# Column totals stopped at two partial sums and finished by accumulating matmuls, with the mask fuse split into a scale and an add over more columns

A Trainium2 kernel in raw Bass, reviewed for correctness before it was run.

## The reference

~~~python
import numpy as np
import jax
import jax.numpy as jnp
def _softmax(x, axis=-1):
    return jax.nn.softmax(x, axis=axis)
def _gelu(x):
    return jax.nn.gelu(x, approximate=True)
def _silu(x):
    return jax.nn.silu(x)
def _sigmoid(x):
    return jax.nn.sigmoid(x)
def _layernorm(x, axis=-1, eps=1e-05):
    m = jnp.mean(x, axis=axis, keepdims=True)
    v = jnp.var(x, axis=axis, keepdims=True)
    return (x - m) / jnp.sqrt(v + eps)
def _scatter_add(tgt, idx, src, axis=0):
    return tgt.at[idx].add(src)
def _segment_sum(src, seg, n):
    return jax.ops.segment_sum(src, seg, n)
kernel_name = 'mk_adj_preln_d1_adj_r2_474416'
def setup_inputs(seed: int=0):
    np.random.seed(seed)
    _w = jnp.asarray
    def _rec_inputs():
        import jax
        import jax.numpy as jnp
        _gk = jax.random.key(seed)
        x = -9.806e-05 + 1 * jax.random.normal(jax.random.fold_in(_gk, 1), (4096, 64), jnp.float32)
        _a = jax.random.bernoulli(jax.random.fold_in(_gk, 2), 0.00390625, (4096, 4096))
        _af = _a.astype(jnp.float32)
        adj = _af
        return (x, adj)
    x, adj = _rec_inputs()
    def _L0_gnn_setup():
        import jax, jax.numpy as jnp
        import numpy as np
        N, D_IN, D_OUT = (4096, 64, 64)
        MAX_NEIGH = 100
        DECAY = 0.5
        key = jax.random.key(seed)
        k1, k2, k3, k4 = jax.random.split(key, 4)
        stdv = 1.0 / np.sqrt(D_OUT)
        inputs = {'input': jax.random.normal(k1, (N, D_IN), dtype=jnp.float32), 'adj': jax.random.randint(k2, (N, N), 0, 2).astype(jnp.float32), 'weight': jax.random.uniform(k3, (D_IN, D_OUT), minval=-stdv, maxval=stdv, dtype=jnp.float32), 'bias': jax.random.uniform(k4, (D_OUT,), minval=-stdv, maxval=stdv, dtype=jnp.float32)}
        return inputs
    _L0_gnn_all = _L0_gnn_setup()
    _L0_gnn_in = {k: v for k, v in _L0_gnn_all.items() if k in ('weight', 'bias')}
    del _L0_gnn_all
    return {'x': x, 'adj': adj, 'L0_gnn_weight': _L0_gnn_in['weight'], 'L0_gnn_bias': _L0_gnn_in['bias']}
def reference(x, adj, L0_gnn_weight, L0_gnn_bias):
    import jax
    import jax.numpy as jnp
    def _L0_gnn_ref(input, adj, weight, bias):
        import jax, jax.numpy as jnp
        import numpy as np
        N, D_IN, D_OUT = (4096, 64, 64)
        MAX_NEIGH = 100
        DECAY = 0.5
        support = input @ weight
        mask = (adj != 0).astype(support.dtype)
        rank = jnp.cumsum(mask, axis=1)
        deg = rank[:, -1:]
        k = jnp.minimum(deg, float(MAX_NEIGH))
        pos = rank - (deg - k)
        w = mask * jnp.where(pos > 0, DECAY ** (k - pos), 0.0)
        out = w @ support + bias
        return out
    h = jnp.maximum(_layernorm(x, axis=-1), 0.0)
    x = x + _L0_gnn_ref(h, adj, L0_gnn_weight, L0_gnn_bias)
    return x
_drawn_inputs = setup_inputs
def setup_inputs(seed=0):
    import zlib
    import numpy as np
    out = dict(_drawn_inputs(seed))
    spreads = {}
    factors = {}
    for name, (base, spread) in spreads.items():
        noise = np.random.default_rng([zlib.crc32(name.encode()), seed]).standard_normal(out[name].shape)
        drawn = base * np.exp(spread * noise) if base else spread * noise
        out[name] = jnp.asarray(drawn.astype(out[name].dtype))
    for name, factor in factors.items():
        out[name] = (out[name] * factor).astype(out[name].dtype)
    return out
~~~

## The kernel before

This version passed the check below.

~~~python
import concourse.bass as bass
from concourse import mybir
from contextlib import ExitStack
def gnn_decay_kernel(nc, x, adj, weight, bias, out):
    fp32 = mybir.dt.float32
    bf16 = mybir.dt.bfloat16
    i16 = mybir.dt.int16
    ALU = mybir.AluOpType
    ACT = mybir.ActivationFunctionType
    AX = mybir.AxisListType
    N, D = x.shape
    P = 128
    T = N // P
    NT = N // P
    GT = 4
    NG = NT // GT
    NC = GT
    LAG = T // 2
    AHEAD = 3
    MAX_NEIGH = 100
    STEP = 128.0
    OWN = 128 * STEP
    FUSED = (2, 7)
    SCALE = 2.0 ** (127 - MAX_NEIGH)
    EPS = 1e-5
    LEVELS = T.bit_length() - 1
    RND = 4
    RT = T // RND
    ROUNDS = range(RND - 1, -1, -1)
    adj_t = adj.rearrange("(q n) j -> n q j", n=NT)
    out_p = out.rearrange("(q m k) d -> m q k d", m=NT // 2, k=2)
    ctx = ExitStack()
    with ctx:
        def sb(name, shape, dt):
            return ctx.enter_context(nc.sbuf_tensor(name, shape, dt))
        def pb(name, shape, dt):
            return ctx.enter_context(nc.psum_tensor(name, shape, dt))
        def sem(name):
            return ctx.enter_context(nc.semaphore(name))
        adj_f = sb("adj_f", [P, GT, N], fp32)
        masks = sb("masks", [P, 2, GT, N], bf16)
        part_sums = [sb(f"part_sums{l}", [P, 2 * P, T >> (l + 1)], bf16) for l in range(LEVELS - 1)]
        totals = sb("totals", [P, 2, GT, P], bf16)
        totals_t = sb("totals_t", [P, 2, GT, P], bf16)
        w_t = sb("w_t", [P, NC, 2, P], bf16)
        support = sb("support", [P, T, 3, D], bf16)
        bias_b = sb("bias_b", [P, D], fp32)
        sum_a = sb("sum_a", [P, 2, D], fp32)
        sum_b = sb("sum_b", [P, 2, D], fp32)
        x_sb = sb("x_sb", [P, T, D], fp32)
        xb = x_sb
        cen = sb("cen", [P, T, D], fp32)
        h = cen
        h_t = sb("h_t", [P, T // 2, P], fp32)
        rest = sb("rest", [P, T, D], fp32)
        sq = rest
        row_sum = sb("row_sum", [P, T], fp32)
        mean = sb("mean", [P, T], fp32)
        sq_sum = sb("sq_sum", [P, T], fp32)
        var_eps = sb("var_eps", [P, T], fp32)
        std, rough, newton_a, newton_b = (sb(n, [P, T], fp32) for n in ("std", "rough", "newton_a", "newton_b"))
        rstd = sb("rstd", [P, T], fp32)
        w2 = sb("w2", [P, P], fp32)
        ident_f = sb("ident_f", [P, P], fp32)
        ident = sb("ident", [P, P], bf16)
        diag_past = sb("diag_past", [P, P], bf16)
        behind = sb("behind", [P, P], bf16)
        ones = sb("ones", [P, P], bf16)
        offset = sb("offset", [P, P], bf16)
        chain = [pb(f"chain{c}", [P, 512], fp32) for c in range(NC)]
        acc = pb("acc", [P, 2, 2, 512], fp32)
        def support_ps(n):
            return (chain[2], chain[3], acc[:, 1, 0, :], acc[:, 1, 1, :])[n]
        x_loaded = sem("x_loaded")
        bias_loaded = sem("bias_loaded")
        weight_loaded = sem("weight_loaded")
        adj_loaded = [sem(f"adj_loaded{k}") for k in range(GT)]
        zeroed = sem("zeroed")
        w2_zeroed = sem("w2_zeroed")
        consts_ready = sem("consts_ready")
        ln_step = sem("ln_step")
        sum_ready = sem("sum_ready")
        mean_ready = sem("mean_ready")
        cen_ready = sem("cen_ready")
        sq_ready = sem("sq_ready")
        std_ready = sem("std_ready")
        h_ready = sem("h_ready")
        h_turned = sem("h_turned")
        h_t_ready = sem("h_t_ready")
        support_ps_ready = sem("support_ps_ready")
        high_ready = sem("high_ready")
        rest_ready = sem("rest_ready")
        low_ready = sem("low_ready")
        middle_ready = sem("middle_ready")
        mask_ready = sem("mask_ready")
        halved = sem("halved")
        fused = sem("fused")
        totals_ready = sem("totals_ready")
        totals_turned = sem("totals_turned")
        totals_t_ready = sem("totals_t_ready")
        chain_ready = [sem(f"chain_ready{c}") for c in range(NC)]
        w_ready = [sem(f"w_ready{c}") for c in range(NC)]
        pair_ready = sem("pair_ready")
        low_added = sem("low_added")
        middle_added = sem("middle_added")
        xb_ready = sem("xb_ready")
        rows_done = sem("rows_done")
        stored = sem("stored")
        block = ctx.enter_context(nc.Block())
        @block.sync
        def _(sp):
            sp.dma_start(x_sb[:, :, :], x.rearrange("(p t) d -> p t d", t=T)).then_inc(x_loaded, 16)
            for k in range(GT):
                sp.dma_start(adj_f[:, k, :], adj_t[k]).then_inc(adj_loaded[k], 16)
            with sp.Fori(1, NG) as g:
                for k in range(GT):
                    sp.wait_ge(mask_ready, GT * g + (k + 1 - GT))
                    sp.dma_start(adj_f[:, k, :], adj_t[GT * g + k]).then_inc(adj_loaded[k], 16)
            with sp.Fori(0, 2 * NG) as q:
                sp.wait_ge(rows_done, q + 1)
                sp.dma_start(out_p[q], xb[:, bass.ds(2 * q, 2), :]).then_inc(stored, 16)
            sp.wait_ge(stored, 16 * 2 * NG)
        @block.gpsimd
        def _(pool):
            nc.gpsimd.memset(w2[:, :], 0.0).then_inc(w2_zeroed, 1)
            nc.gpsimd.memset(ident_f[:, :], 0.0).then_inc(zeroed, 1)
            nc.gpsimd.memset(ident[:, :], 0.0).then_inc(zeroed, 1)
            nc.gpsimd.memset(diag_past[:, :], 0.0).then_inc(zeroed, 1)
            nc.gpsimd.memset(behind[:, :], -STEP / OWN).then_inc(zeroed, 1)
            nc.gpsimd.memset(ones[:, :], 1.0).then_inc(consts_ready, 1)
            nc.gpsimd.memset(offset[:, :], -(OWN - MAX_NEIGH * STEP) / P).then_inc(consts_ready, 1)
            pool.wait_ge(zeroed, 4)
            for m, value in ((ident_f, 1.0), (ident, 1.0), (diag_past, -(OWN + STEP) / OWN)):
                nc.gpsimd.affine_select(out=m[:, :], in_=m[:, :], compare_op=ALU.not_equal, fill=value, base=0,
                                        pattern=[[-1, P]], channel_multiplier=1).then_inc(consts_ready, 1)
            nc.gpsimd.affine_select(out=behind[:, :], in_=behind[:, :], compare_op=ALU.is_gt, fill=0.0, base=0,
                                    pattern=[[-1, P]], channel_multiplier=1).then_inc(consts_ready, 1)
            pool.wait_ge(mean_ready, 1)
            nc.gpsimd.tensor_tensor(cen[:, :, :], x_sb[:, :, :], mean[:, :].unsqueeze(2).to_broadcast([P, T, D]),
                                    ALU.subtract).then_inc(cen_ready, 1)
            pool.wait_ge(ln_step, 7)
            pool.wait_ge(cen_ready, 1)
            for r in ROUNDS:
                ts = slice(r * RT, (r + 1) * RT)
                nc.gpsimd.tensor_tensor(h[:, ts, :], cen[:, ts, :],
                                        rstd[:, ts].unsqueeze(2).to_broadcast([P, RT, D]),
                                        ALU.mult).then_inc(h_ready, 1)
            for n, r in enumerate(ROUNDS):
                ts = slice(r * RT, (r + 1) * RT)
                if n:
                    pool.wait_ge(rest_ready, n + 1)
                    nc.gpsimd.tensor_copy(support[:, ts, 1, :], rest[:, ts, :]).then_inc(middle_ready, 1)
                pool.wait_ge(middle_ready, n + 1)
                nc.gpsimd.tensor_tensor(support[:, ts, 2, :], rest[:, ts, :], support[:, ts, 1, :],
                                        ALU.subtract).then_inc(low_ready, 1)
            pool.wait_ge(bias_loaded, 16)
            nc.gpsimd.tensor_tensor(xb[:, :, :], x_sb[:, :, :],
                                    bias_b[:, :].unsqueeze(1).to_broadcast([P, NT, D]),
                                    ALU.add).then_inc(xb_ready, 1)
        @block.scalar
        def _(act):
            act.wait_ge(w2_zeroed, 1)
            act.dma_start(w2[0:D, 0:D], weight).then_inc(weight_loaded, 16)
            act.dma_start(w2[D:2 * D, D:2 * D], weight).then_inc(weight_loaded, 16)
            act.dma_start(bias_b[:, :], bias.rearrange("(a d) -> a d", a=1).to_broadcast([P, D]))\
               .then_inc(bias_loaded, 16)
            act.wait_ge(cen_ready, 1)
            nc.scalar.activation(sq[:, :, :], cen[:, :, :], ACT.Square).then_inc(sq_ready, 1)
            act.wait_ge(ln_step, 2)
            nc.scalar.activation(std[:, :], var_eps[:, :], ACT.Sqrt).then_inc(std_ready, 1)
            def turn_h(n):
                r = ROUNDS[n]
                act.wait_ge(h_turned, n + 1)
                nc.scalar.activation(h_t[:, 4 * r:4 * r + 4, :],
                                     acc[:, 1, n % 2, :].rearrange("p (a b) -> p a b", a=4),
                                     ACT.Relu).then_inc(h_t_ready, 1)
            def high_part(n):
                r = ROUNDS[n]
                act.wait_ge(support_ps_ready, n + 1)
                nc.scalar.activation(support[:, r * RT:(r + 1) * RT, 0, :],
                                     support_ps(n).rearrange("p (t d) -> p t d", d=D),
                                     ACT.Copy, scale=SCALE).then_inc(high_ready, 1)
            def middle_part(n):
                ts = slice(ROUNDS[n] * RT, (ROUNDS[n] + 1) * RT)
                act.wait_ge(rest_ready, n + 1)
                nc.scalar.activation(support[:, ts, 1, :], rest[:, ts, :], ACT.Copy).then_inc(middle_ready, 1)
            def turn_out(v, i):
                b, p = i // 2 % 2, i % 2
                act.wait_ge(totals_turned, 4 * v + (i + 1))
                nc.scalar.activation(totals_t[:, b, 2 * p:2 * p + 2, :],
                                     acc[:, b, p, 6 * D:6 * D + P].bitcast(bf16).rearrange("p (k i) -> p k i", k=2),
                                     ACT.Copy).then_inc(totals_t_ready, 1)
            def weigh(c, n, slot):
                act.wait_ge(chain_ready[c], n + 1)
                nc.scalar.activation(w_t[:, c, slot, :].bitcast(i16), chain[c][:, :P],
                                     ACT.Relu).then_inc(w_ready[c], 1)
            def phase(v, i, first, last):
                for n in range(LAG):
                    if n == LAG - AHEAD + 1 and i + 1 < 2 * NG:
                        turn_out(v, i + 1)
                    for c in range(NC):
                        m = LAG * (i - c // 2) + n
                        if not (first and c >= 2) and not (last and c < 2):
                            weigh(c, 4 * LAG * v + m, m % 2)
            for n in range(RND):
                turn_h(n)
                if n:
                    high_part(n - 1)
            middle_part(0)
            turn_out(0, 0)
            high_part(RND - 1)
            phase(0, 0, True, False)
            for i in (1, 2, 3):
                phase(0, i, False, False)
            with act.Fori(0, NG // 2 - 2) as v:
                for i in (4, 5, 6, 7):
                    phase(v, i, False, False)
            for i in range(2 * NG - 4, 2 * NG + 1):
                phase(0, i, False, i == 2 * NG)
        @block.vector
        def _(dve):
            dve.wait_ge(x_loaded, 16)
            nc.vector.reduce_sum(row_sum[:, :], x_sb[:, :, :], AX.X).then_inc(sum_ready, 1)
            dve.wait_ge(sum_ready, 1)
            nc.vector.tensor_scalar(mean[:, :], row_sum[:, :], 1.0 / D, None, ALU.mult).then_inc(mean_ready, 1)
            def mask(v, i, h2):
                b, k, g = i // 2 % 2, i % 2 * 2 + h2, i // 2
                dve.wait_ge(adj_loaded[k], 32 * v + 16 * (g + 1))
                if g >= 2:
                    dve.wait_ge(chain_ready[k], 2 * T * v + T * (g - 1))
                nc.vector.tensor_scalar(masks[:, b, k, :], adj_f[:, k, :], 0.0, OWN,
                                        ALU.not_equal, ALU.mult).then_inc(mask_ready, 1)
            def tiles(i):
                b, p = i // 2 % 2, i % 2
                return masks[:, b, 2 * p:2 * p + 2, :].rearrange("q k (p t) -> q (k p) t", t=T)
            def halve(v, i, l):
                b, p = i // 2 % 2, i % 2
                half = T >> (l + 1)
                if l:
                    dve.wait_ge(halved, 4 * (LEVELS - 1) * v + ((LEVELS - 1) * i + l))
                    src = part_sums[l - 1]
                else:
                    dve.wait_ge(mask_ready, 8 * v + 2 * (i + 1))
                    src = tiles(i)
                if half == 1 and i >= 4:
                    dve.wait_ge(rows_done, 4 * v + (i - 3))
                if half > 1:
                    nc.vector.tensor_tensor(part_sums[l][:, :, :], src[:, :, 0:half], src[:, :, half:2 * half],
                                            ALU.add).then_inc(halved, 1)
                else:
                    nc.vector.tensor_tensor(totals[:, b, 2 * p:2 * p + 2, :].rearrange("q k p -> q (k p)"),
                                            src[:, :, 0], src[:, :, 1], ALU.add).then_inc(totals_ready, 1)
            def fuse(i, steps):
                m = tiles(i)
                nc.vector.scalar_tensor_tensor(out=m[:, :, 0:steps], in0=m[:, :, 1:steps + 1],
                                               scalar=-(OWN + STEP) / OWN, in1=m[:, :, 0:steps], op0=ALU.mult,
                                               op1=ALU.add).then_inc(fused, 1)
            def combine(v, i, part):
                b, p = i // 2 % 2, i % 2
                ps = acc[:, b, p, 0:6 * D].rearrange("q (k s d) -> q k s d", k=2, s=3)
                rows = xb[:, bass.ds(8 * v + 2 * i, 2), :]
                if part == 0:
                    dve.wait_ge(pair_ready, 4 * v + (i + 1))
                    nc.vector.tensor_tensor(sum_a[:, :, :], ps[:, :, 2, :], rows, ALU.add).then_inc(low_added, 1)
                if part == 1:
                    dve.wait_ge(low_added, 4 * v + (i + 1))
                    nc.vector.tensor_tensor(sum_b[:, :, :], ps[:, :, 1, :], sum_a[:, :, :],
                                            ALU.add).then_inc(middle_added, 1)
                if part == 2:
                    dve.wait_ge(middle_added, 4 * v + (i + 1))
                    nc.vector.tensor_tensor(rows, ps[:, :, 0, :], sum_b[:, :, :], ALU.add).then_inc(rows_done, 1)
            def rest_part(n):
                ts = slice(ROUNDS[n] * RT, (ROUNDS[n] + 1) * RT)
                dve.wait_ge(high_ready, n + 1)
                nc.vector.scalar_tensor_tensor(
                    out=rest[:, ts, :], in0=support_ps(n).rearrange("p (t d) -> p t d", d=D), scalar=SCALE,
                    in1=support[:, ts, 0, :], op0=ALU.mult, op1=ALU.subtract).then_inc(rest_ready, 1)
            def rstd_rows():
                dve.wait_ge(sq_ready, 1)
                nc.vector.reduce_sum(sq_sum[:, :], sq[:, :, :], AX.X).then_inc(ln_step, 1)
                dve.wait_ge(ln_step, 1)
                nc.vector.tensor_scalar(var_eps[:, :], sq_sum[:, :], 1.0 / D, EPS, ALU.mult, ALU.add)\
                    .then_inc(ln_step, 1)
                dve.wait_ge(std_ready, 1)
                nc.vector.reciprocal(rough[:, :], std[:, :]).then_inc(ln_step, 1)
                dve.wait_ge(ln_step, 3)
                nc.vector.tensor_tensor(newton_a[:, :], rough[:, :], rough[:, :], ALU.mult).then_inc(ln_step, 1)
                dve.wait_ge(ln_step, 4)
                nc.vector.tensor_tensor(newton_b[:, :], newton_a[:, :], var_eps[:, :], ALU.mult).then_inc(ln_step, 1)
                dve.wait_ge(ln_step, 5)
                nc.vector.tensor_scalar(newton_a[:, :], newton_b[:, :], -0.5, 1.5, ALU.mult, ALU.add)\
                    .then_inc(ln_step, 1)
                dve.wait_ge(ln_step, 6)
                nc.vector.tensor_tensor(rstd[:, :], newton_a[:, :], rough[:, :], ALU.mult).then_inc(ln_step, 1)
            mask(0, 0, 0)
            rstd_rows()
            mask(0, 0, 1)
            for l in range(LEVELS):
                halve(0, 0, l)
                if l == 2:
                    rest_part(0)
            rest_part(1)
            def pair(v, i):
                mask(v, i, 0)
                mask(v, i, 1)
                for l in range(LEVELS):
                    halve(v, i, l)
                    if i >= 4 and l == 1:
                        fuse(i, FUSED[1])
                    if i >= 4 and l in (0, 2, 3):
                        combine(v, i - 4, (0, 2, 3).index(l))
            pair(0, 1)
            rest_part(2)
            rest_part(3)
            fuse(0, FUSED[0])
            fuse(1, FUSED[1])
            for i in (2, 3):
                pair(0, i)
                fuse(i, FUSED[1])
            dve.wait_ge(xb_ready, 1)
            with dve.Fori(0, NG // 2 - 1) as v:
                for i in (4, 5, 6, 7):
                    pair(v, i)
            for i in range(4):
                for part in range(3):
                    combine(NG // 2 - 1, i, part)
        @block.tensor
        def _(pe):
            pe.wait_ge(consts_ready, 5)
            def turn_h(n):
                pe.wait_ge(h_ready, n + 1)
                if n >= 2:
                    pe.wait_ge(h_t_ready, n - 1)
                for q in range(4):
                    t = ROUNDS[n] * RT + 2 * q
                    last = nc.tensor.transpose(acc[:, 1, n % 2, q * P:(q + 1) * P],
                                               h[:, t:t + 2, :].rearrange("p t d -> p (t d)"), ident_f[:, :])
                last.then_inc(h_turned, 1)
            def make_support(n):
                pe.wait_ge(h_t_ready, n + 1)
                for q in range(4):
                    last = nc.tensor.matmul(support_ps(n)[:, q * P:(q + 1) * P], h_t[:, 4 * ROUNDS[n] + q, :],
                                            w2[:, :], start=True, stop=True)
                last.then_inc(support_ps_ready, 1)
            pe.wait_ge(weight_loaded, 32)
            for n in range(RND):
                turn_h(n)
                if n:
                    make_support(n - 1)
            def turn_totals(u, j, p):
                q = 2 * j + p
                pe.wait_ge(totals_ready, 4 * u + (q + 1))
                for k in (2 * p, 2 * p + 1):
                    at = 6 * D + k % 2 * P // 2
                    last = nc.tensor.transpose(acc[:, j % 2, p, at:at + P // 2].bitcast(bf16), totals[:, j % 2, k, :],
                                               ident[:, :])
                last.then_inc(totals_turned, 1)
            def columns(b, c, s):
                return masks[:, b, c, :].rearrange("q (p t) -> q p t", t=T)[:, :, T - 1 - s]
            def count(u, j, c, s):
                b = j % 2
                steps = FUSED[not (isinstance(u, int) and u == 0 and j == 0 and c < 2)]
                if s == 0:
                    pe.wait_ge(totals_t_ready, 4 * u + (2 * j + c // 2 + 1))
                if not (isinstance(u, int) and u == 0 and j == 0 and s == 0):
                    pe.wait_ge(w_ready[c], 2 * T * u + (T * j + s))
                if s == T - steps:
                    pe.wait_ge(fused, 4 * u + (2 * j + c // 2 + 1))
                if s == 0:
                    nc.tensor.matmul(chain[c][:, :P], behind[:, :], totals_t[:, b, c, :],
                                     start=True, stop=False, skip_group_check=True)
                    nc.tensor.matmul(chain[c][:, :P], offset[:, :], ones[:, :],
                                     start=False, stop=False, skip_group_check=True)
                elif s < T - steps:
                    nc.tensor.matmul(chain[c][:, :P], columns(b, c, s - 1), diag_past[:, :],
                                     start=False, stop=False, skip_group_check=True)
                nc.tensor.matmul(chain[c][:, :P], columns(b, c, s), ident[:, :],
                                 start=False, stop=True, skip_group_check=True).then_inc(chain_ready[c], 1)
            def product(b, c, s):
                at = c % 2 * 3 * D
                mm = nc.tensor.matmul(acc[:, b, c // 2, at:at + 3 * D], w_t[:, c, s % 2, :],
                                      support[:, T - 1 - s, :, :].rearrange("p s d -> p (s d)"),
                                      start=(s == 0 and c % 2 == 0), stop=(s == T - 1), skip_group_check=True)
                if s == T - 1 and c % 2:
                    mm.then_inc(pair_ready, 1)
            def beat(u, j, c, s, first):
                count(u, j, c, s)
                if s:
                    if first and c < 2 and (s - 1) % RT == 0:
                        pe.wait_ge(low_ready, (s - 1) // RT + 1)
                    product(j % 2, c, s - 1)
                elif not first:
                    product(1 - j % 2, c, T - 1)
            def group(u, j, first, after):
                for s in range(T):
                    if s == LAG - AHEAD:
                        turn_totals(u, j, 1)
                    if s == T - AHEAD and after:
                        turn_totals(u, j + 1, 0)
                    for c in (0, 1):
                        beat(u, j, c, s, first)
                    for c in (2, 3):
                        if s >= LAG:
                            beat(u, j, c, s - LAG, first)
                        elif not first:
                            beat(u, j - 1, c, s + T - LAG, False)
            turn_totals(0, 0, 0)
            make_support(RND - 1)
            group(0, 0, True, True)
            with pe.Fori(0, NG // 2 - 1) as u:
                for j in (1, 2):
                    group(u, j, False, True)
            group(0, NG - 1, False, False)
            for c in (0, 1):
                pe.wait_ge(w_ready[c], NG * T)
                product(1, c, T - 1)
            for s in range(T - LAG, T):
                for c in (2, 3):
                    beat(0, NG - 1, c, s, False)
            for c in (2, 3):
                pe.wait_ge(w_ready[c], NG * T)
                product(1, c, T - 1)
_INS = ["x", "adj", "L0_gnn_weight", "L0_gnn_bias"]
def kernel(**inputs):
    import numpy as np
    import concourse.bacc as bacc
    from concourse import mybir as mb
    from concourse.bass_utils import run_bass_kernel_spmd
    nc = bacc.Bacc("TRN2", target_bir_lowering=False, num_devices=1)
    arrays, args = {}, []
    for name in _INS:
        a = np.ascontiguousarray(inputs[name])
        arrays[f"in_{name}"] = a
        args.append(nc.dram_tensor(f"in_{name}", a.shape, mb.dt.from_np(a.dtype), kind="ExternalInput").ap())
    shape = inputs["x"].shape
    args.append(nc.dram_tensor("out_0", shape, mb.dt.float32, kind="ExternalOutput").ap())
    gnn_decay_kernel(nc, *args)
    r = run_bass_kernel_spmd(nc, [arrays], core_ids=[0])
    return r.results[0]["out_0"]
~~~

## The change

The change shortens the Vector engine's reduction tree by one level: it stops at two bf16 partial sums per tile. The TensorEngine adds and transposes them through accumulating identity matmuls into an fp32 PSUM region, and ScalarE copies that region out. The in-place fuse becomes a `tensor_scalar` into a `scaled` buffer followed by a `tensor_tensor` add, both able to use faster bf16 modes, so ten columns per tile are fused instead of seven. `AHEAD` is shortened, the combine steps are moved between the remaining levels, and the TensorEngine now waits for all six constants.

~~~diff
--- before.py
+++ after.py
@@ -13,18 +13,19 @@
     T = N // P
     NT = N // P
     GT = 4
     NG = NT // GT
-    NC = GT
+    CHAINS = GT
     LAG = T // 2
-    AHEAD = 3
+    AHEAD = 2
     MAX_NEIGH = 100
     STEP = 128.0
     OWN = 128 * STEP
-    FUSED = (2, 7)
+    FUSED = (2, 10)
     SCALE = 2.0 ** (127 - MAX_NEIGH)
     EPS = 1e-5
-    LEVELS = T.bit_length() - 1
+    SUMS = 2
+    LEVELS = (T // SUMS).bit_length() - 1
     RND = 4
     RT = T // RND
     ROUNDS = range(RND - 1, -1, -1)
     adj_t = adj.rearrange("(q n) j -> n q j", n=NT)
@@ -39,11 +40,12 @@
             return ctx.enter_context(nc.semaphore(name))
         adj_f = sb("adj_f", [P, GT, N], fp32)
         masks = sb("masks", [P, 2, GT, N], bf16)
         part_sums = [sb(f"part_sums{l}", [P, 2 * P, T >> (l + 1)], bf16) for l in range(LEVELS - 1)]
-        totals = sb("totals", [P, 2, GT, P], bf16)
+        sums = sb("sums", [P, 2, GT, P, SUMS], bf16)
         totals_t = sb("totals_t", [P, 2, GT, P], bf16)
-        w_t = sb("w_t", [P, NC, 2, P], bf16)
+        scaled = sb("scaled", [P, 2 * P, FUSED[1]], bf16)
+        w_t = sb("w_t", [P, CHAINS, 2, P], bf16)
         support = sb("support", [P, T, 3, D], bf16)
         bias_b = sb("bias_b", [P, D], fp32)
         sum_a = sb("sum_a", [P, 2, D], fp32)
         sum_b = sb("sum_b", [P, 2, D], fp32)
@@ -66,9 +68,9 @@
         diag_past = sb("diag_past", [P, P], bf16)
         behind = sb("behind", [P, P], bf16)
         ones = sb("ones", [P, P], bf16)
         offset = sb("offset", [P, P], bf16)
-        chain = [pb(f"chain{c}", [P, 512], fp32) for c in range(NC)]
+        chain = [pb(f"chain{c}", [P, 512], fp32) for c in range(CHAINS)]
         acc = pb("acc", [P, 2, 2, 512], fp32)
         def support_ps(n):
             return (chain[2], chain[3], acc[:, 1, 0, :], acc[:, 1, 1, :])[n]
         x_loaded = sem("x_loaded")
@@ -93,14 +95,15 @@
         low_ready = sem("low_ready")
         middle_ready = sem("middle_ready")
         mask_ready = sem("mask_ready")
         halved = sem("halved")
+        scaled_ready = sem("scaled_ready")
         fused = sem("fused")
-        totals_ready = sem("totals_ready")
+        sums_ready = sem("sums_ready")
         totals_turned = sem("totals_turned")
         totals_t_ready = sem("totals_t_ready")
-        chain_ready = [sem(f"chain_ready{c}") for c in range(NC)]
-        w_ready = [sem(f"w_ready{c}") for c in range(NC)]
+        chain_ready = [sem(f"chain_ready{c}") for c in range(CHAINS)]
+        w_ready = [sem(f"w_ready{c}") for c in range(CHAINS)]
         pair_ready = sem("pair_ready")
         low_added = sem("low_added")
         middle_added = sem("middle_added")
         xb_ready = sem("xb_ready")
@@ -187,9 +190,9 @@
             def turn_out(v, i):
                 b, p = i // 2 % 2, i % 2
                 act.wait_ge(totals_turned, 4 * v + (i + 1))
                 nc.scalar.activation(totals_t[:, b, 2 * p:2 * p + 2, :],
-                                     acc[:, b, p, 6 * D:6 * D + P].bitcast(bf16).rearrange("p (k i) -> p k i", k=2),
+                                     acc[:, b, p, 0:2 * P].rearrange("p (k i) -> p k i", k=2),
                                      ACT.Copy).then_inc(totals_t_ready, 1)
             def weigh(c, n, slot):
                 act.wait_ge(chain_ready[c], n + 1)
                 nc.scalar.activation(w_t[:, c, slot, :].bitcast(i16), chain[c][:, :P],
@@ -197,9 +200,9 @@
             def phase(v, i, first, last):
                 for n in range(LAG):
                     if n == LAG - AHEAD + 1 and i + 1 < 2 * NG:
                         turn_out(v, i + 1)
-                    for c in range(NC):
+                    for c in range(CHAINS):
                         m = LAG * (i - c // 2) + n
                         if not (first and c >= 2) and not (last and c < 2):
                             weigh(c, 4 * LAG * v + m, m % 2)
             for n in range(RND):
@@ -241,21 +244,27 @@
                     src = part_sums[l - 1]
                 else:
                     dve.wait_ge(mask_ready, 8 * v + 2 * (i + 1))
                     src = tiles(i)
-                if half == 1 and i >= 4:
+                if half == SUMS and i >= 4:
                     dve.wait_ge(rows_done, 4 * v + (i - 3))
-                if half > 1:
+                if half > SUMS:
                     nc.vector.tensor_tensor(part_sums[l][:, :, :], src[:, :, 0:half], src[:, :, half:2 * half],
                                             ALU.add).then_inc(halved, 1)
                 else:
-                    nc.vector.tensor_tensor(totals[:, b, 2 * p:2 * p + 2, :].rearrange("q k p -> q (k p)"),
-                                            src[:, :, 0], src[:, :, 1], ALU.add).then_inc(totals_ready, 1)
-            def fuse(i, steps):
+                    nc.vector.tensor_tensor(sums[:, b, 2 * p:2 * p + 2, :, :].rearrange("q k p s -> q (k p) s"),
+                                            src[:, :, 0:half], src[:, :, half:2 * half],
+                                            ALU.add).then_inc(sums_ready, 1)
+            def scale(v, i, steps):
+                if not (isinstance(v, int) and v == 0 and i == 0):
+                    dve.wait_ge(fused, 4 * v + i)
+                nc.vector.tensor_scalar(scaled[:, :, 0:steps], tiles(i)[:, :, 1:steps + 1], -(OWN + STEP) / OWN, None,
+                                        ALU.mult).then_inc(scaled_ready, 1)
+            def fuse(v, i, steps):
                 m = tiles(i)
-                nc.vector.scalar_tensor_tensor(out=m[:, :, 0:steps], in0=m[:, :, 1:steps + 1],
-                                               scalar=-(OWN + STEP) / OWN, in1=m[:, :, 0:steps], op0=ALU.mult,
-                                               op1=ALU.add).then_inc(fused, 1)
+                dve.wait_ge(scaled_ready, 4 * v + (i + 1))
+                nc.vector.tensor_tensor(m[:, :, 0:steps], m[:, :, 0:steps], scaled[:, :, 0:steps],
+                                        ALU.add).then_inc(fused, 1)
             def combine(v, i, part):
                 b, p = i // 2 % 2, i % 2
                 ps = acc[:, b, p, 0:6 * D].rearrange("q (k s d) -> q k s d", k=2, s=3)
                 rows = xb[:, bass.ds(8 * v + 2 * i, 2), :]
@@ -304,20 +313,26 @@
                 mask(v, i, 0)
                 mask(v, i, 1)
                 for l in range(LEVELS):
                     halve(v, i, l)
+                    if i >= 4 and l == 0:
+                        combine(v, i - 4, 0)
                     if i >= 4 and l == 1:
-                        fuse(i, FUSED[1])
-                    if i >= 4 and l in (0, 2, 3):
-                        combine(v, i - 4, (0, 2, 3).index(l))
+                        scale(v, i, FUSED[1])
+                        combine(v, i - 4, 1)
+                    if i >= 4 and l == 2:
+                        fuse(v, i, FUSED[1])
+                        combine(v, i - 4, 2)
             pair(0, 1)
             rest_part(2)
             rest_part(3)
-            fuse(0, FUSED[0])
-            fuse(1, FUSED[1])
+            for i in (0, 1):
+                scale(0, i, FUSED[i])
+                fuse(0, i, FUSED[i])
             for i in (2, 3):
                 pair(0, i)
-                fuse(i, FUSED[1])
+                scale(0, i, FUSED[1])
+                fuse(0, i, FUSED[1])
             dve.wait_ge(xb_ready, 1)
             with dve.Fori(0, NG // 2 - 1) as v:
                 for i in (4, 5, 6, 7):
                     pair(v, i)
@@ -325,9 +340,9 @@
                 for part in range(3):
                     combine(NG // 2 - 1, i, part)
         @block.tensor
         def _(pe):
-            pe.wait_ge(consts_ready, 5)
+            pe.wait_ge(consts_ready, 6)
             def turn_h(n):
                 pe.wait_ge(h_ready, n + 1)
                 if n >= 2:
                     pe.wait_ge(h_t_ready, n - 1)
@@ -348,13 +363,15 @@
                 if n:
                     make_support(n - 1)
             def turn_totals(u, j, p):
                 q = 2 * j + p
-                pe.wait_ge(totals_ready, 4 * u + (q + 1))
+                pe.wait_ge(sums_ready, 4 * u + (q + 1))
                 for k in (2 * p, 2 * p + 1):
-                    at = 6 * D + k % 2 * P // 2
-                    last = nc.tensor.transpose(acc[:, j % 2, p, at:at + P // 2].bitcast(bf16), totals[:, j % 2, k, :],
-                                               ident[:, :])
+                    at = k % 2 * P
+                    for n in range(SUMS):
+                        last = nc.tensor.matmul(acc[:, j % 2, p, at:at + P], sums[:, j % 2, k, :, n], ident[:, :],
+                                                start=(k % 2 == 0 and n == 0), stop=(n == SUMS - 1),
+                                                skip_group_check=True)
                 last.then_inc(totals_turned, 1)
             def columns(b, c, s):
                 return masks[:, b, c, :].rearrange("q (p t) -> q p t", t=T)[:, :, T - 1 - s]
             def count(u, j, c, s):
~~~

## The check

The check is the build for the chip, then a run in the instruction-level simulator with its race detector on. The run must end, and the outputs must be finite and agree with the reference within bounds. The ways it can end:

A. it passes
B. a data race: two accesses to the same memory (SBUF, PSUM or DRAM) that nothing orders, a PSUM bank conflict among them
C. a semaphore race: a wait that different increments can meet, or an increment or clear that is not ordered with a wait and can change what the wait sees
D. deadlock or hang: instructions wait on each other for ever, whether the build finds the cycle, the simulator stops, or the run times out
E. NaN or inf turns up in an output or on the way
F. wrong values: finite, but they differ from the reference by more than the check allows
G. a read of memory that was never written or still holds another tile's data, or an access out of bounds
H. the build refuses the kernel: no space, an operand or instruction that the hardware rules do not allow, or a check of the builder such as low-precision accumulation
I. the chip stops the program with an error

## The review, before the run

**Least trusted: the accumulator banks.** Totals used columns 384:512 of `acc[:, b, p]`, clear of the products in 0:384. They now land in `acc[:, j % 2, p, at:at + P]`, columns 0:256, on top of the accumulators.
- Before the write: for pair i >= 4, `dve.wait_ge(rows_done, 4 * v + (i - 3))` precedes the `sums` write. Combine parts 0, 1 and 2 of pair i-4 run at l = 0, 1, 2 and the wait sits at l = 3. PE then waits `sums_ready`, so all three bank reads are complete.
- After the write: `turn_out` reads the bank. `count` at s == 0 waits `totals_t_ready` before `product` restarts the bank at the next beat.
- Pairs 2 and 3 reuse banks that held `support_ps(2)` and `support_ps(3)`. PE has passed `low_ready` >= 4 at s = 25, before `turn_totals(0, 1, 0)` at s = 30, so those reads are done.

**Written bits.** `start=(k % 2 == 0 and n == 0)` clears the bank once. Columns 0:128 are overwritten, then added to. Columns 128:256 find clear bits, are overwritten, then added to. The first product clears the bank again, so bits left in 192:256 do not reach chain 1 or 3. The PSUM page of the Trainium skill states this bank-wide clearing.

**Levels.** LEVELS = 4, with halves 16, 8, 4, 2. Three `part_sums` buffers suffice and l = 3 writes `sums` with shape [128, 256, 2]. `halved` gains 3 per pair, matching `4 * (LEVELS - 1) * v + ((LEVELS - 1) * i + l)`. The multiplier is now 12, not a power of two; this looks like ordinary register arithmetic.

**Scale and fuse.** `fused` and `scaled_ready` each gain one per pair.
- `scale` waits `fused` >= 4v+i, so the last reader of `scaled` has finished. `fuse` waits `scaled_ready` >= 4v+i+1.
- `halve(…, 1)` waits for level 0, so the original mask is read before the in-place write.
- Fusing writes t = 0..9. PE reads unfused t >= 10 up to s = 21 and waits `fused` at s = 22. For pair 0 the limits are t = 0..1 and s = 30, and `FUSED[i]` agrees with `count`.

**Deadlock.**
- `turn_totals(j, 1)` is at s = 14 and `turn_out` at n = 15, before the weigh that PE needs at s = 16. The s = 30 case mirrors it.
- Pair 2j+2 needs `pair_ready` of pair 2j-2, given at s = 0 of group j. Pair 2j+1 needs pair 2j-3, given at s = 16 of group j-1.
- The first fuses need only `rest_part(3)`, which depends on `make_support(3)` ahead of group 0.

**Reuse of `sums` and `part_sums`.** `sums` of pair i-4 was read before that pair's `pair_ready`, which the DVE has waited for. The last partial sum keeps the earlier kernel's ordering: it is overwritten only after a later DVE completion has been awaited.

**Constants.** The increments are two memsets, three selects in the loop and `behind`'s select, six in all. `pe.wait_ge(consts_ready, 6)` is reachable.

**Space.** SBUF rises from 202,368 to 208,512 bytes per partition, against about 212,992 usable. PSUM stays at eight banks.

**Layouts.** `sums[:, j % 2, k, :, n]` is a [128, 128] operand of stride 2, and the matmul by `ident` transposes it. `turn_out` reads the same 256 fp32 columns. No use of `NC`, `totals` or `totals_ready` survives.

**Numerics.** Partial sums are at most 16·2^14 and totals at most 32·2^14, exact in bf16. 16384·(-1.0078125) = -16512 = -129·128 is exact, and so is the sum -128. Results match the earlier form.

Chances: A 88%, B 4%, C 1%, D 2%, E 0.5%, F 2%, G 0.5%, H 1.5%, I 0.5%.

Forecast: A

## The result

The version passed the check.

## An earlier try

An earlier version of this change failed with a data race:

~~~text
RaceCondition: Single-core race (core 0)
WRITE(scaled) without proper synchronization with prior op READ(scaled) which is DVE instruction #27, but this WRITE is only synchronized with DVE instructions through #26.
Prior Instruction I-1991 : DVE TensorTensor wait:S[scaled_ready]>=1 out=[dt.bfloat16@masks_set:[[32768, 128], [32, 256], [1, 2]]] in=[dt.bfloat16@masks_set:[[32768, 128], [32, 256], [1, 2]], dt.bfloat16@scaled_set:[[1792, 128], [7, 256], [1, 2]]] op=AluOpType.add  update:S[fused]++1
Current Instruction I-1992 : DVE TensorScalarPtr out=[dt.bfloat16@scaled_set:[[1792, 128], [1, 1792]]] in=[dt.bfloat16@masks_set+8193:[[32768, 128], [32, 256], [1, 7]], -1.0078125] op0=AluOpType.mult reverse0=False op1=AluOpType.bypass reverse1=False apply_transpose=False is_tensor_scalar_addr=False is_scalar_tensor_tensor=False is_tensor_tensor_scan=False negate_second_output=False  update:S[scaled_ready]++1
~~~

From that version to this one:

~~~diff
--- before.py
+++ after.py
@@ -14,13 +14,13 @@
     NT = N // P
     GT = 4
     NG = NT // GT
-    NC = GT
+    CHAINS = GT
     LAG = T // 2
-    AHEAD = 3
+    AHEAD = 2
     MAX_NEIGH = 100
     STEP = 128.0
     OWN = 128 * STEP
-    FUSED = (2, 7)
+    FUSED = (2, 10)
     SCALE = 2.0 ** (127 - MAX_NEIGH)
     EPS = 1e-5
     SUMS = 2
@@ -44,7 +44,7 @@
         sums = sb("sums", [P, 2, GT, P, SUMS], bf16)
         totals_t = sb("totals_t", [P, 2, GT, P], bf16)
         scaled = sb("scaled", [P, 2 * P, FUSED[1]], bf16)
-        w_t = sb("w_t", [P, NC, 2, P], bf16)
+        w_t = sb("w_t", [P, CHAINS, 2, P], bf16)
         support = sb("support", [P, T, 3, D], bf16)
         bias_b = sb("bias_b", [P, D], fp32)
         sum_a = sb("sum_a", [P, 2, D], fp32)
@@ -69,7 +69,7 @@
         behind = sb("behind", [P, P], bf16)
         ones = sb("ones", [P, P], bf16)
         offset = sb("offset", [P, P], bf16)
-        chain = [pb(f"chain{c}", [P, 512], fp32) for c in range(NC)]
+        chain = [pb(f"chain{c}", [P, 512], fp32) for c in range(CHAINS)]
         acc = pb("acc", [P, 2, 2, 512], fp32)
         def support_ps(n):
             return (chain[2], chain[3], acc[:, 1, 0, :], acc[:, 1, 1, :])[n]
@@ -101,8 +101,8 @@
         sums_ready = sem("sums_ready")
         totals_turned = sem("totals_turned")
         totals_t_ready = sem("totals_t_ready")
-        chain_ready = [sem(f"chain_ready{c}") for c in range(NC)]
-        w_ready = [sem(f"w_ready{c}") for c in range(NC)]
+        chain_ready = [sem(f"chain_ready{c}") for c in range(CHAINS)]
+        w_ready = [sem(f"w_ready{c}") for c in range(CHAINS)]
         pair_ready = sem("pair_ready")
         low_added = sem("low_added")
         middle_added = sem("middle_added")
@@ -201,7 +201,7 @@
                 for n in range(LAG):
                     if n == LAG - AHEAD + 1 and i + 1 < 2 * NG:
                         turn_out(v, i + 1)
-                    for c in range(NC):
+                    for c in range(CHAINS):
                         m = LAG * (i - c // 2) + n
                         if not (first and c >= 2) and not (last and c < 2):
                             weigh(c, 4 * LAG * v + m, m % 2)
@@ -255,6 +255,8 @@
                                             src[:, :, 0:half], src[:, :, half:2 * half],
                                             ALU.add).then_inc(sums_ready, 1)
             def scale(v, i, steps):
+                if not (isinstance(v, int) and v == 0 and i == 0):
+                    dve.wait_ge(fused, 4 * v + i)
                 nc.vector.tensor_scalar(scaled[:, :, 0:steps], tiles(i)[:, :, 1:steps + 1], -(OWN + STEP) / OWN, None,
                                         ALU.mult).then_inc(scaled_ready, 1)
             def fuse(v, i, steps):
@@ -339,7 +341,7 @@
                     combine(NG // 2 - 1, i, part)
         @block.tensor
         def _(pe):
-            pe.wait_ge(consts_ready, 5)
+            pe.wait_ge(consts_ready, 6)
             def turn_h(n):
                 pe.wait_ge(h_ready, n + 1)
                 if n >= 2:
~~~

## Why

**`scaled`.** This is the place the earlier try decides. There, `scale` had no wait on `fused`. The detector stopped on a DVE TensorScalarPtr writing `scaled` straight after the TensorTensor that read it. The write was ordered only "through #26", while the reader was #27.

- The reader waits `S[scaled_ready]>=1` and covers two columns, so it is pair 0's fuse. The writer covers seven columns, so it is pair 1's scale in that version.
- Program order on one engine did not count as ordering. The passing version adds `dve.wait_ge(fused, 4 * v + i)`. For pair 1 that is `fused >= 1`, which is exactly pair 0's fuse.
- In the opposite direction, `dve.wait_ge(scaled_ready, 4 * v + (i + 1))` makes the fuse wait for its scale. Both semaphores gain one per pair, so the counts hold over the three trips with i = 4..7.
- By reading, the new wait matters most between pairs 0 and 1. At later pairs, `halve` waits on `halved` increments from instructions after the previous fuse. Dropping it only there is not run.

**Accumulator banks.** Totals now share columns 0:256 with the products. DVE reads the old products in `combine` at l = 0, 1, 2. At l = 3, `if half == SUMS and i >= 4:` waits `rows_done`, writes `sums`, and PE waits `sums_ready` before touching the bank. Leaving `half == 1` there would have removed the wait silently, since `half` now ends at 2. Whether the detector would then object is not run. After the write, `count` waits `totals_t_ready` at s == 0, so ScalarE has read the totals before the first product of that pair.

**Accumulation flags.** `start=(k % 2 == 0 and n == 0)` clears the bank's bits once. The first partial sum overwrites and the second adds. A start on every n would replace the first sum with the second, and with no start at all nothing in `turn_totals` would clear the bank's bits. Both are not run. A start at n == 0 of the odd k as well should be harmless, because clearing touches bits and not data (Trainium skill, "PSUM — Partial Sum Buffer"). Later, chain 0 or 2 restarts the bank before chain 1 or 3 writes to it.

**Fused columns.** `fuse` changes t = 0..9. PE reads t = 31 - s, so up to s = 21 it reads only t >= 10, and it waits `fused` at s = 22. Pair 0 changes t = 0..1 and waits at s = 30. `count` picks its number from the same `FUSED`, so writer and reader agree. Different widths in the two places would give a race, or a doubled or missing subtraction (not run).

**Order of `turn_totals` and `turn_out`.** With `AHEAD = 2`, PE turns totals at s = 14 and 30, except pair 0's, which both engines handle before their loops. ScalarE copies at n = 15 of each phase but the last two, ahead of the weigh for that step. PE needs the result at s = 16 or at the next s = 0. Before n = 15, ScalarE has needed only chain results that PE issues up to s = 14, or s = 30 in the second half, so these two engines alone form no cycle here.

**Numbers.** -16512 and -128 are exact in bf16, and totals are at most 32 multiples of 2^14. The two-step fuse therefore gives what the single instruction gave.

**Not settled.** The earlier try stopped at its first race. It does not show whether `consts_ready` 5 would have failed later; the kernel before the change passed with 5. It also does not show whether `AHEAD = 3` or seven columns would have passed once the wait was added.

## On a chip

The Trainium skill ("VectorE: DVE Perf Modes") measures stale same-engine reads after writes when no semaphore separates them, and here each scale-to-fuse step and its reverse has a wait in the code. Nothing shown measures this kernel on a chip, so its speed there is open. By that page's alignment condition, the scale's source, which starts at column 1 of two-byte data, is not 4-byte aligned and may miss the packed mode.

## The review in hindsight

The forecast was right, and so was the deciding step: "`scale` waits `fused` >= 4v+i, so the last reader of `scaled` has finished." That is the line whose absence made the earlier try race. The review also paired it with the `scaled_ready` wait and checked that both semaphores gain one per pair.

The review ranked the accumulator banks as the place of least trust and gave `scaled` one bullet. It did not single out the straight-line loop `for i in (0, 1):`, where one pair's fuse is directly followed by the next pair's scale with no other wait between them. That is where the ordering is thinnest and where the earlier try failed.

Its remark that the multiplier 12 "looks like ordinary register arithmetic" was left unproved; the pass closes it for the build and the simulator.

## What to carry to other kernels

When one instruction is split into two through a new scratch buffer, check both directions: the consumer must wait for the producer, and the next producer must wait for the last consumer. In hand-synchronised code this holds even when both run on one engine, as the earlier try showed for the second direction. Look first at prologues, where two uses of the buffer may stand back to back without the waits that separate them in the steady loop.
